# A change to a kernel

A Trainium2 kernel in Tile for eight cores. Each change is traced through the code before it is run; then its result is given, and at the end why.

## The inputs

From the reference program:

~~~python
kernel_name = 'mk_perceiver_d1_seqx_r2_034023'
~~~

The reference program's inputs, by name, type and shape, before any split over the cores:

~~~text
x: bfloat16 [32, 32, 512]
ctx_1024: bfloat16 [32, 257, 512]
L0_xattn_Wq: bfloat16 [512, 512]
L0_xattn_bq: bfloat16 [512]
L0_xattn_Wk: bfloat16 [512, 512]
L0_xattn_bk: bfloat16 [512]
L0_xattn_Wv: bfloat16 [512, 512]
L0_xattn_bv: bfloat16 [512]
L0_xattn_Wo: bfloat16 [512, 512]
L0_xattn_bo: bfloat16 [512]
L0_attn_Wqkv: bfloat16 [512, 512]
L0_attn_temp: bfloat16 [16, 1]
L0_attn_Wout: bfloat16 [512, 512]
L0_attn_bout: bfloat16 [512]
L0_ffn_q_w: bfloat16 [1024, 512]
L0_ffn_k_w: bfloat16 [1024, 512]
L0_ffn_v_w: bfloat16 [64, 512, 128]
L0_ffn_o_w: bfloat16 [64, 128, 512]
L0_ffn_sel_v_w: bfloat16 [64, 512]
L0_ffn_sel_o_w: bfloat16 [64, 512]
L0_ffn_route_scale: bfloat16 [1]
~~~

## The kernel

This version passes the check below.

~~~python
from concourse import mybir
F32 = mybir.dt.float32
BF = mybir.dt.bfloat16
I32 = mybir.dt.int32
ALU = mybir.AluOpType
ACTF = mybir.ActivationFunctionType
AX = mybir.AxisListType
ENG = mybir.EngineType
from concourse.libnrt import PhysicalAddress, TRN2_NUM_CORES_PER_NODE, get_dma_mask_from_physical, logical_to_physical_core_id
def chip_phys(arm):
    base = arm.logical - arm.logical % 8
    place = [logical_to_physical_core_id(c % TRN2_NUM_CORES_PER_NODE, arm.node_id_4, trn_type="TRN2") for c in range(base, base + 8)]
    return place
def input_shard_spec():
    b = ("core_a", "core_b", "hbm")
    return {"x": (b, None, None), "ctx_1024": (b, None, None), "L0_ffn_o_w": (None, None, "hbm")}
def kernel(tc, ins, outs):
    nc = tc.nc
    x, ctx = ins["x"], ins["ctx_1024"]
    out = outs[0]
    with (
        tc.sbuf_pool(name="sb", bufs=1) as sb,
        tc.sbuf_pool(name="wk", bufs=1) as wk,
        tc.sbuf_pool(name="w2p", bufs=3) as w2p,
        tc.sbuf_pool(name="big", bufs=19) as big,
        tc.psum_pool(name="pX", bufs=1) as pX,
        tc.psum_pool(name="pY", bufs=1) as pY,
        tc.manual_schedule(engines={ENG.PE, ENG.DVE, ENG.Activation, ENG.Pool, ENG.SP}),
    ):
        x_sb = sb.tile([128, 512], BF, name="x_sb")
        c_sb = sb.tile([32, 4, 512], BF, name="c_sb")
        bq4 = sb.tile([4, 128], BF, name="bq4")
        rows = sb.tile([1, 3, 512], BF, name="rows")
        tr_r = sb.tile([1, 17], BF, name="tr_r")
        nc.sync.dma_start(out=x_sb[:], in_=x[:, :, :].rearrange("b t d -> (b t) d"))
        nc.scalar.preload_act_table_set("natural_log_exp_and_others")
        nc.scalar.dma_start(out=c_sb[:], in_=ctx[:, 0:32, :].rearrange("b t d -> t b d"))
        nc.scalar.dma_start(out=bq4[:], in_=ins["L0_xattn_bq"][:].rearrange("(c p) -> c p", p=128))
        nc.scalar.dma_start(out=rows[:, 0, :], in_=ins["L0_xattn_bv"][:].rearrange("(a o) -> a o", a=1))
        wts = {}
        def load(key, n=4, pc=False):
            ts = []
            for g in range(n // 4):
                t = big.tile([128, 4, 512], BF, name="bigw")
                if pc:
                    nc.sync.dma_start(out=t[:].rearrange("p (a c) o -> p a c o", a=2),
                                      in_=ins[key][:, :].rearrange("(a p c) o -> p a c o", a=2, c=2))
                else:
                    nc.sync.dma_start(out=t[:], in_=ins[key][:, :].rearrange("(c p) o -> p c o", p=128)[:, 4 * g : 4 * g + 4, :])
                ts.append(t)
            wts[key] = ts[0] if n == 4 else ts
        load("L0_xattn_Wk", pc=True)
        load("L0_xattn_Wq", pc=True)
        load("L0_xattn_Wv", pc=True)
        load("L0_attn_Wqkv")
        load("L0_xattn_Wo")
        load("L0_attn_Wout")
        selw = sb.tile([128, 512], BF, name="selw")
        nc.sync.dma_start(out=selw[0:64, :], in_=ins["L0_ffn_sel_v_w"][:, :])
        nc.sync.dma_start(out=selw[64:128, :], in_=ins["L0_ffn_sel_o_w"][:, :])
        load("L0_ffn_q_w", 8)
        load("L0_ffn_k_w", 8)
        vw, ow = ins["L0_ffn_v_w"], ins["L0_ffn_o_w"]
        vts, ots = [], []
        for h in range(16):
            t = big.tile([128, 4, 4, 128], BF, name="bigw")
            nc.sync.dma_start(out=t[:].rearrange("p e (a c) q -> p (e a) (c q)", a=2),
                              in_=vw[4 * h : 4 * h + 4].rearrange("e (a p c) q -> p (e a) (c q)", a=2, c=2))
            vts.append(t)
        for h in range(8):
            t = big.tile([128, 8, 256], BF, name="bigw")
            nc.sync.dma_start(out=t[:], in_=ow[8 * h : 8 * h + 8, :, :].rearrange("e p d -> p e d"))
            ots.append(t)
        ident = sb.tile([128, 132], BF, name="ident")
        idn = ident[:, 0:128]
        bones = ident[:, 128:132]
        ones32 = sb.tile([128, 32], BF, name="ones32")
        nc.gpsimd.memset(ones32[:], 1.0)
        eps = sb.tile([128, 1], F32, name="eps")
        zw = sb.tile([128, 512], BF, name="zw")
        mask = sb.tile([128, 32], BF, name="mask")
        ones_r = sb.tile([1, 128], BF, name="ones_r")
        hsel = sb.tile([128, 4], F32, name="hsel")
        ordi = sb.tile([128, 8], I32, name="ordi")
        nc.vector.memset(zw[:], 0.0)
        nc.vector.memset(idn, 1.0)
        nc.vector.memset(eps[:], 1e-5)
        nc.vector.memset(mask[:], 0.0)
        nc.vector.memset(ones_r[:], 1.0)
        nc.gpsimd.affine_select(out=idn, in_=idn, compare_op=ALU.is_equal, fill=0.0, base=0,
                                pattern=[[-1, 128]], channel_multiplier=1)
        for b in range(4):
            nc.gpsimd.affine_select(out=mask[32 * b : 32 * b + 32, :], in_=mask[32 * b : 32 * b + 32, :],
                                    compare_op=ALU.is_ge, fill=-1e30, base=0, pattern=[[-1, 32]], channel_multiplier=1)
        nc.gpsimd.dma_start(out=rows[:, 1, :], in_=ins["L0_xattn_bo"][:].rearrange("(a o) -> a o", a=1))
        nc.gpsimd.dma_start(out=tr_r[:, 0:16], in_=ins["L0_attn_temp"][:, :].rearrange("h a -> a h"))
        nc.gpsimd.dma_start(out=tr_r[:, 16:17], in_=ins["L0_ffn_route_scale"][:].rearrange("(a o) -> a o", a=1))
        nc.gpsimd.dma_start(out=rows[:, 2, :], in_=ins["L0_attn_bout"][:].rearrange("(a o) -> a o", a=1))
        nc.gpsimd.memset(bones, 0.0)
        nc.gpsimd.memset(hsel[:], 0.0)
        for b in range(4):
            nc.gpsimd.memset(ident[32 * b : 32 * b + 32, 128 + b : 129 + b], 1.0)
            nc.gpsimd.memset(hsel[32 * b : 32 * b + 32, b : b + 1], 1.0)
        for e in range(8):
            nc.gpsimd.memset(ordi[:, e : e + 1], e)
        every = [sb.tile([128, 8, 256], BF, name=f"every{j}") for j in range(2)]
        for t in every:
            nc.gpsimd.memset(t[:], 0.0)
        gobn = [sb.tile([128, 2, 8, 4, 32], BF, name=f"gobn{g}") for g in range(4)]
        x2r = sb.tile([128, 2, 256], F32, name="x2r")
        with tc.collective(replica_groups=[list(range(8))], shared_outs=[t[:] for t in [*every, *gobn, x2r]], sems=7) as cc:
            resA = pX.tile([128, 512], F32, name="resA")
            resB = pY.tile([128, 512], F32, name="resB")
            res = [resA[:, 0:256], resB[:, 0:256]]
            spin_t = [resB]
            def spin(n):
                for _ in range(n):
                    nc.tensor.matmul(spin_t[0][:], lhsT=zw[:, 0:128], rhs=zw[:], start=True, stop=True)
            def copy(eng, o, i):
                if eng == "v":
                    nc.vector.tensor_copy(o, i)
                else:
                    nc.scalar.copy(o, i)
            def mm4(o, ls, rs, start=True, stop=True, skip=False):
                for c in range(4):
                    nc.tensor.matmul(o, lhsT=ls(c), rhs=rs(c), start=start and c == 0, stop=stop and c == 3,
                                     skip_group_check=skip)
            def halves(t):
                return [t[:, 0:256], t[:, 256:512]]
            def chunk(t, i):
                return t.rearrange("o (a p c) -> o a c p", a=2, c=2)[:, i // 2, i % 2, :]
            class LN:
                def __init__(self, srcs):
                    self.srcs = srcs
                    st = wk.tile([128, 2, 6], F32, name="st")
                    for a in range(2):
                        nc.vector.bn_stats(out=st[:, a, :], in_=srcs[a])
                    self.mv = wk.tile([128, 2], F32, name="mv")
                    nc.vector.bn_aggr(out=self.mv[:], in_=st[:])
                    self.nm = wk.tile([128, 1], F32, name="nmean")
                    nc.vector.tensor_scalar(self.nm[:], self.mv[:, 0:1], -1.0, None, ALU.mult)
                    lv = wk.tile([128, 1], F32, name="lv")
                    nc.scalar.activation(lv[:], self.mv[:, 1:2], ACTF.Ln, bias=eps[:])
                    self.rs = wk.tile([128, 1], F32, name="rstd")
                    nc.scalar.activation(self.rs[:], lv[:], ACTF.Exp, scale=-0.5)
                    self.h = [wk.tile([128, 256], BF, name=f"ln{a}") for a in range(2)]
                def norm(self):
                    nb = wk.tile([128, 1], F32, name="nb")
                    nc.scalar.activation(nb[:], self.nm[:], ACTF.Copy, scale=self.rs[:])
                    nc.scalar.activation(self.h[1][:], self.srcs[1], ACTF.Identity, scale=self.rs[:], bias=nb[:])
                    nc.vector.tensor_scalar(self.h[0][:], self.srcs[0], self.mv[:, 0:1], self.rs[:], ALU.subtract, ALU.mult)
                def to(self, dst, pv4):
                    for a in range(2):
                        for c in range(2):
                            nc.tensor.transpose(pv4[:, 2 * a + c, :], self.h[a][:].rearrange("t (p c) -> t c p", c=2)[:, c, :], idn)
                    nc.vector.tensor_copy(dst[:], pv4)
            with tc.psum_pool(name="pt", bufs=2) as pt:
                def transposes(dst, srcs):
                    p = pt.tile([128, 8, 128], BF, name="tp")
                    n = len(srcs)
                    for i, s in enumerate(srcs):
                        nc.tensor.transpose(p[:, i, :], s, idn)
                    def evacuate(eng):
                        pv = p[:, 0:n, :]
                        if len(dst.shape) == 4:
                            pv = pv.rearrange("p (a b) t -> p a b t", a=2)
                        copy(eng, dst, pv)
                    return evacuate
                selT = sb.tile([128, 4, 128], BF, name="selT")
                qkT = [sb.tile([128, 4, 8, 128], BF, name=f"qkT{j}") for j in range(2)]
                wqkvT = sb.tile([128, 4, 512], BF, name="wqkvT")
                woutT = sb.tile([128, 4, 512], BF, name="woutT")
                wq_n, wo_n = wts["L0_attn_Wqkv"], wts["L0_attn_Wout"]
                todo = []
                for c in (0, 2):
                    todo.append((wqkvT[:, c : c + 2, :].rearrange("p c (a b) -> p (c a) b", a=4),
                                 [chunk(wq_n[:, ob, :], cc) for cc in (c, c + 1) for ob in range(4)]))
                for c in (0, 2):
                    todo.append((woutT[:, c : c + 2, :].rearrange("p c (a b) -> p (c a) b", a=4),
                                 [wo_n[:, ob, 128 * cc : 128 * cc + 128] for cc in (c, c + 1) for ob in range(4)]))
                todo.append((selT[:], [chunk(selw[:], c) for c in range(4)]))
                for j, key in enumerate(("L0_ffn_q_w", "L0_ffn_k_w")):
                    for g in range(2):
                        for c in (0, 2):
                            todo.append((qkT[j][:, c : c + 2, 4 * g : 4 * g + 4, :],
                                         [chunk(wts[key][g][:, i, :], cc) for cc in (c, c + 1) for i in range(4)]))
                def fill(engs):
                    for e in engs:
                        transposes(*todo.pop(0))(e)
                with tc.psum_pool(name="ps1", bufs=1) as ps1:
                    s1 = [ps1.tile([128, 2, 512], F32, name=f"s1{i}") for i in range(2)]
                    Wk, Wv, Wq = (wts["L0_xattn_" + n] for n in ("Wk", "Wv", "Wq"))
                    def premask(r):
                        nc.tensor.matmul(s1[r // 2][:, r % 2, 0:128].rearrange("t (c k) -> t c k", c=4), lhsT=idn,
                                         rhs=mask[:].unsqueeze(1).broadcast_to([128, 4, 32]), start=True, stop=True)
                    spin(5)
                    ln1 = LN(halves(x_sb))
                    cT = sb.tile([128, 4, 128], BF, name="cT")
                    cps = pt.tile([128, 8, 128], BF, name="tp")
                    for b in range(4):
                        for c in range(4):
                            nc.tensor.transpose(cps[:, c, 32 * b : 32 * b + 32], chunk(c_sb[:, b, :], c), ident[0:32, 0:32])
                    nc.vector.tensor_copy(cT[:], cps[:, 0:4, :])
                    for a in range(2):
                        nc.vector.tensor_scalar(ln1.h[a][:], ln1.srcs[a], ln1.mv[:, 0:1], ln1.rs[:], ALU.subtract, ALU.mult)
                    for r in (1, 2, 3):
                        premask(r)
                    spin(3)
                    h1T = sb.tile([128, 4, 128], BF, name="h1T")
                    ln1.to(h1T, pt.tile([128, 8, 128], BF, name="tp")[:, 0:4, :])
                    kT = sb.tile([128, 4, 128], BF, name="kT")
                    for co in range(4):
                        mm4(s1[0][:, 0, 128 * co : 128 * co + 128], lambda c: Wk[:, c, 128 * co : 128 * co + 128], lambda c: cT[:, c, :])
                    nc.scalar.copy(kT[:], s1[0][:, 0, :])
                    nc.tensor.matmul(resA[:].rearrange("p (c t) -> p c t", c=4), lhsT=bq4[:],
                                     rhs=ident[0:4, 0:4].unsqueeze(2).broadcast_to([4, 4, 128]), start=True, stop=True)
                    for co in range(4):
                        cs = slice(128 * co, 128 * co + 128)
                        mm4(resA[:, cs], lambda c: Wq[:, c, cs], lambda c: h1T[:, c, :], start=False, skip=True)
                    premask(0)
                    qT = sb.tile([128, 4, 128], BF, name="qT")
                    nc.scalar.copy(qT[:], resA[:])
                    spin(1)
                    for g in range(2):
                        for c in range(4):
                            for b in range(4):
                                for r in (2 * g, 2 * g + 1):
                                    nc.tensor.matmul(s1[g][32 * b : 32 * b + 32, r % 2, 32 * c : 32 * c + 32],
                                                     lhsT=qT[32 * r : 32 * r + 32, c, 32 * b : 32 * b + 32],
                                                     rhs=kT[32 * r : 32 * r + 32, c, 32 * b : 32 * b + 32], start=False, stop=True,
                                                     tile_position=(32 * r, 32 * b), skip_group_check=True)
                    lg = [t[:, :, 0:128].rearrange("t r (c k) -> t r c k", c=4) for t in s1]
                    sh = [128, 2, 4, 32]
                    mx = wk.tile([128, 4, 4], F32, name="mx")
                    df = wk.tile([128, 4, 4, 32], F32, name="df")
                    ex = sb.tile([128, 4, 4, 32], BF, name="ex1")
                    at = sb.tile([128, 4, 4, 32], BF, name="at1")
                    exT = sb.tile([128, 4, 4, 32], BF, name="exT")
                    sm = wk.tile([128, 4, 4], F32, name="sm1")
                    rc = wk.tile([128, 4, 4], F32, name="rc1")
                    S = [slice(0, 2), slice(2, 4)]
                    nc.tensor.matmul(resA[:], lhsT=ones_r[:], rhs=rows[:, 0, :], start=True, stop=False)
                    mm4(resA[:], lambda c: cT[:, c, :], lambda c: Wv[:, c, :], start=False)
                    v_sb = sb.tile([128, 512], BF, name="v_sb")
                    for s in S:
                        nc.vector.tensor_reduce(mx[:, s, :], lg[s.start // 2], AX.X, ALU.max)
                    for s in S:
                        nc.vector.tensor_tensor(df[:, s], lg[s.start // 2], mx[:, s, :].unsqueeze(3).broadcast_to(sh), ALU.subtract)
                        nc.scalar.activation(ex[:, s], df[:, s], ACTF.Exp, scale=32 ** -0.5)
                    nc.scalar.copy(v_sb[:], resA[:])
                    fill("aa")
                    spin(1)
                    for a in range(2):
                        nc.tensor.matmul(res[a], lhsT=ones_r[:], rhs=rows[:, 1, 256 * a : 256 * a + 256], start=True, stop=False)
                        nc.tensor.matmul(res[a], lhsT=idn, rhs=halves(x_sb)[a], start=False, stop=False)
                    def half_sum(s):
                        nc.vector.tensor_reduce(sm[:, s, :], ex[:, s], AX.X, ALU.add)
                        nc.vector.reciprocal(rc[:, s, :], sm[:, s, :])
                    def half_norm(s):
                        nc.vector.tensor_tensor(at[:, s], ex[:, s], rc[:, s, :].unsqueeze(3).broadcast_to(sh), ALU.mult)
                    def half_tr(s):
                        nc.vector.transpose(exT[:, s].rearrange("p r c q -> p (r c q)"), at[:, s].rearrange("p r c k -> p (r c k)"))
                    half_sum(S[0])
                    half_norm(S[0])
                    half_sum(S[1])
                    half_tr(S[0])
                    half_norm(S[1])
                    half_tr(S[1])
                    ev = transposes(*todo.pop(0))
                    for r in range(4):
                        for c in range(4):
                            for b in range(4):
                                h = 4 * c + r
                                nc.tensor.matmul(s1[b // 2][32 * r : 32 * r + 32, b % 2, 128 + 32 * c : 160 + 32 * c],
                                                 lhsT=v_sb[32 * b : 32 * b + 32, 32 * h : 32 * h + 32],
                                                 rhs=exT[32 * b : 32 * b + 32, r, c, :], start=True, stop=True,
                                                 tile_position=(32 * b, 32 * r), skip_group_check=True)
                    ev2 = transposes(*todo.pop(0))
                    oT = sb.tile([128, 4, 128], BF, name="oT")
                    oTv = oT[:].rearrange("p c (b q) -> p c b q", b=4)
                    for i, eng in enumerate("va"):
                        copy(eng, oTv[:, :, 2 * i : 2 * i + 2], s1[i][:, :, 128:256].rearrange("p b (c q) -> p c b q", c=4))
                    ev("v")
                    ev2("a")
                    Wo = wts["L0_xattn_Wo"]
                    for a in range(2):
                        mm4(res[a], lambda c: oT[:, c, :], lambda c: Wo[:, c, 256 * a : 256 * a + 256], start=False)
                with tc.psum_pool(name="pm", bufs=3, reuse_waits="tile") as pm, tc.psum_pool(name="ph", bufs=1, reuse_waits="tile") as ph:
                    def ph_tile(spinning):
                        t = ph.tile([128, 512], F32, name="hT")
                        spin_t[0] = t
                        return t[:] if spinning else t[:].bitcast(BF)[:, 0:512].rearrange("p (i t) -> p i t", i=4)
                    smp = pm.tile([128, 512], F32, name="mm")
                    tbp = smp[:, 32:49]
                    nc.tensor.matmul(tbp, lhsT=ones_r[:], rhs=tr_r[:], start=True, stop=True)
                    trb = sb.tile([128, 17], F32, name="trb")
                    nc.scalar.copy(trb[:], tbp)
                    hselt = sb.tile([128, 4, 4], F32, name="hselt")
                    nc.gpsimd.tensor_tensor(hselt[:], trb[:, 0:16].rearrange("p (c h) -> p c h", c=4),
                                            hsel[:].unsqueeze(1).broadcast_to([128, 4, 4]), ALU.mult)
                    ph_tile(True)
                    ln2 = LN(res)
                    fill("v")
                    ln2.norm()
                    fill("va")
                    h2T = sb.tile([128, 4, 128], BF, name="h2T")
                    ln2.to(h2T, ph_tile(False))
                    ph_tile(True)
                    wnat = pm.tile([128, 512], F32, name="mm")
                    mm4(wnat[:], lambda c: h2T[:, c, :], lambda c: wqkvT[:, c, :])
                    w2n = sb.tile([128, 512], BF, name="w2n")
                    nc.scalar.activation(w2n[:], wnat[:], ACTF.Square)
                    wp = pm.tile([128, 4, 128], F32, name="mm")
                    ssp = smp[:, 0:16]
                    for co in range(4):
                        mm4(wp[:, co, :], lambda c: wqkvT[:, c, 128 * co : 128 * co + 128], lambda c: h2T[:, c, :])
                    w2T = sb.tile([128, 4, 128], BF, name="w2T")
                    nc.scalar.activation(w2T[:], wp[:], ACTF.Square)
                    wpc = wk.tile([128, 4, 128], BF, name="wpc")
                    nc.scalar.copy(wpc[:], wp[:])
                    for c in range(4):
                        nc.tensor.matmul(ssp[:, 4 * c : 4 * c + 4], lhsT=w2n[:, 128 * c : 128 * c + 128], rhs=bones, start=True, stop=True)
                    l2p = smp[:, 16:32]
                    ssm = wk.tile([128, 16], F32, name="ssm")
                    nc.vector.tensor_scalar(ssm[:], ssp, 1e-24, None, ALU.max)
                    rn = wk.tile([128, 16], F32, name="rn")
                    nc.vector.reciprocal(rn[:], ssm[:])
                    R = wk.tile([128, 16, 4], BF, name="R")
                    nc.vector.tensor_tensor(R[:].rearrange("p (c b) h -> p c b h", c=4),
                                            rn[:].rearrange("p (c b) -> p c b", c=4).unsqueeze(3).broadcast_to([128, 4, 4, 4]),
                                            hselt[:].unsqueeze(2).broadcast_to([128, 4, 4, 4]), ALU.mult)
                    spin(3)
                    for c in range(4):
                        for b in range(4):
                            nc.tensor.matmul(l2p[32 * b : 32 * b + 32, 4 * c : 4 * c + 4], lhsT=w2T[:, c, 32 * b : 32 * b + 32],
                                             rhs=R[:, 4 * c + b, :], start=True, stop=True, skip_group_check=True)
                    nm = wk.tile([128, 1], F32, name="nm")
                    nc.vector.tensor_reduce(nm[:], l2p, AX.X, ALU.max, negate=True)
                    e2 = wk.tile([128, 16], F32, name="e2")
                    s2 = wk.tile([128, 1], F32, name="s2")
                    nc.scalar.activation(e2[:], l2p, ACTF.Exp, bias=nm[:], accum_out=s2[:])
                    e2r = sb.tile([128, 16, 32], BF, name="e2r")
                    for g in range(2):
                        gs = slice(8 * g, 8 * g + 8)
                        nc.scalar.activation(e2r[:, gs, :], l2p[:, gs].unsqueeze(2).broadcast_to([128, 8, 32]), ACTF.Exp, bias=nm[:])
                    r2 = wk.tile([128, 1], F32, name="r2")
                    nc.vector.reciprocal(r2[:], s2[:])
                    br = wk.tile([128, 4], BF, name="br")
                    nc.vector.tensor_scalar(br[:], bones, r2[:], None, ALU.mult)
                    Pib = wk.tile([128, 16, 4], BF, name="Pib")
                    nc.vector.tensor_tensor(Pib[:], e2[:].unsqueeze(2).broadcast_to([128, 16, 4]),
                                            br[:].unsqueeze(1).broadcast_to([128, 16, 4]), ALU.mult)
                    idr = wk.tile([128, 128], BF, name="idr")
                    nc.vector.tensor_scalar(idr[:], idn, r2[:], None, ALU.mult)
                    fill("a")
                    spin(2)
                    sd = smp[:, 64:80]
                    dd = smp[:, 80:96]
                    for dst, w in ((sd, None), (dd, w2n)):
                        for c in range(4):
                            for r in range(4):
                                h = 4 * c + r
                                nc.tensor.matmul(dst[32 * r : 32 * r + 32, 4 * c : 4 * c + 4],
                                                 lhsT=w[:, 32 * h : 32 * h + 32] if w else ones32[:], rhs=Pib[:, h, :],
                                                 start=True, stop=True, tile_position=(0, 32 * r), skip_group_check=True)
                    pib = pm.tile([128, 4, 128], F32, name="mm")
                    for c in range(4):
                        nc.tensor.matmul(pib[:, c, :], lhsT=e2r[:, 4 * c : 4 * c + 4, :].rearrange("t h d -> t (h d)"), rhs=idr[:],
                                         start=True, stop=True)
                    for a in range(2):
                        nc.tensor.matmul(res[a], lhsT=ones_r[:], rhs=rows[:, 2, 256 * a : 256 * a + 256], start=False, stop=False, skip_group_check=True)
                    fill("aa")
                    se = wk.tile([128, 16], F32, name="se")
                    den = wk.tile([128, 16], F32, name="den")
                    rden = wk.tile([128, 16], F32, name="rden")
                    coef = wk.tile([128, 16], F32, name="coef")
                    o2T = sb.tile([128, 4, 128], BF, name="o2T")
                    wc = wk.tile([128, 4, 128], F32, name="wc")
                    nc.vector.tensor_scalar(se[:], sd, 1e-8, None, ALU.add)
                    nc.vector.tensor_tensor(den[:], dd, se[:], ALU.add)
                    nc.vector.reciprocal(rden[:], den[:])
                    nc.vector.scalar_tensor_tensor(coef[:], se[:], -1.0, rden[:], ALU.mult, ALU.mult)
                    def scaled(eng, dst, src, g):
                        eng.tensor_tensor(dst.rearrange("p c (b n) -> p (c b) n", b=4), src.rearrange("p c (b n) -> p (c b) n", b=4),
                                                coef[:, 8 * g : 8 * g + 8].unsqueeze(2).broadcast_to([128, 8, 32]), ALU.mult)
                    for g, eng in enumerate((nc.vector, nc.gpsimd)):
                        scaled(eng, wc[:, 2 * g : 2 * g + 2, :], wpc[:, 2 * g : 2 * g + 2, :], g)
                    for g in range(2):
                        s = slice(2 * g, 2 * g + 2)
                        nc.vector.tensor_tensor(o2T[:, s, :], pib[:, s, :], wc[:, s, :], ALU.mult)
                    for g in range(2):
                        for a in range(2):
                            for c in (2 * g, 2 * g + 1):
                                nc.tensor.matmul(res[a], lhsT=o2T[:, c, :], rhs=woutT[:, c, 256 * a : 256 * a + 256],
                                                 start=False, stop=c == 3, skip_group_check=True)
                    ln3 = LN(res)
                    fill("v")
                    spin(1)
                    ln3.norm()
                    fill("va")
                    h3T = sb.tile([128, 4, 128], BF, name="h3T")
                    ln3.to(h3T, ph_tile(False))
                    zp = pm.tile([128, 16, 8], F32, name="mm")
                    mm4(zp[:], lambda c: h3T[:, c, :], lambda c: selT[:, c, :])
                    ez = wk.tile([128, 16, 8], F32, name="ez")
                    nc.scalar.activation(ez[:], zp[:], ACTF.Exp, scale=-1.0)
                    gate = sb.tile([128, 16, 8], F32, name="gate")
                    a_ = wk.tile([128, 16, 8], F32, name="ra")
                    nc.vector.tensor_scalar(a_[:], ez[:], 2.4e17, 1.0, ALU.min, ALU.add)
                    la = wk.tile([128, 16, 8], F32, name="rla")
                    nc.scalar.activation(la[:], a_[:], ACTF.Ln)
                    sg = wk.tile([128, 16, 8], F32, name="rsg")
                    nc.scalar.activation(sg[:], la[:], ACTF.Exp, scale=-1.0)
                    def route(j):
                        s = slice(8 * j, 8 * j + 8)
                        sh = [128, 8, 8]
                        def tl(nm, shape=sh, dt=F32):
                            return wk.tile(shape, dt, name=f"{nm}{j}")
                        def bc(t):
                            return t[:].unsqueeze(2).broadcast_to(sh)
                        key = tl("rkey")
                        nc.vector.tensor_scalar(key[:].bitcast(I32), a_[:, s, :].bitcast(I32), -8, None, ALU.bitwise_and)
                        yield
                        nc.vector.tensor_tensor(key[:].bitcast(I32), key[:].bitcast(I32),
                                                ordi[:].unsqueeze(1).broadcast_to(sh), ALU.bitwise_or)
                        yield
                        m1, m2 = tl("rm1", [128, 8]), tl("rm2", [128, 8])
                        f1, f2 = tl("rf1"), tl("rf2")
                        nc.vector.tensor_reduce(m1[:], key[:], AX.X, ALU.min)
                        yield
                        nc.vector.tensor_tensor(f1[:], key[:], bc(m1), ALU.is_equal)
                        yield
                        k2 = tl("rk2")
                        nc.vector.scalar_tensor_tensor(k2[:], f1[:], 1e30, key[:], ALU.mult, ALU.add)
                        yield
                        nc.vector.tensor_reduce(m2[:], k2[:], AX.X, ALU.min)
                        yield
                        nc.vector.tensor_tensor(f2[:], key[:], bc(m2), ALU.is_le)
                        sm_, pm_, q_ = tl("rsm", [128, 8]), tl("rpm", [128, 8]), tl("rq", [128, 8])
                        nc.vector.tensor_tensor(sm_[:], m1[:], m2[:], ALU.add)
                        yield
                        nc.vector.tensor_tensor(pm_[:], m1[:], m2[:], ALU.mult)
                        G = tl("rG")
                        nc.vector.tensor_tensor(G[:], f2[:], sg[:, s, :], ALU.mult)
                        yield
                        nc.vector.scalar_tensor_tensor(sm_[:], pm_[:], 1e-9, sm_[:], ALU.mult, ALU.max)
                        yield
                        nc.vector.reciprocal(q_[:], sm_[:])
                        yield
                        nc.vector.scalar_tensor_tensor(q_[:], q_[:], trb[:, 16:17], pm_[:], ALU.mult, ALU.mult)
                        yield
                        nc.vector.tensor_tensor(gate[:, s, :], G[:], bc(q_), ALU.mult)
                        yield
                    for _ in zip(route(0), route(1)):
                        pass
                    x2f = sb.tile([128, 512], F32, name="x2f")
                    for a in range(2):
                        nc.scalar.copy(x2f[:, 256 * a : 256 * a + 256], res[a])
                    qkh = [sb.tile([128, 8, 128], BF, name=f"qk{j}") for j in range(2)]
                    def proj(j, g):
                        p = pm.tile([128, 4, 128], F32, name="mm")
                        for i in range(4):
                            mm4(p[:, i, :], lambda c: qkT[j][:, c, 4 * g + i, :], lambda c: h3T[:, c, :])
                        copy("a", qkh[j][:, 4 * g : 4 * g + 4, :], p[:])
                    for j in range(2):
                        for g in range(2):
                            proj(j, g)
                            fill("a"[: len(todo)])
                    assert not todo
            with (
                tc.psum_pool(name="pc", bufs=1, reuse_waits="tile") as pc,
                tc.psum_pool(name="pv", bufs=2, reuse_waits="tile") as pv,
            ):
                vg = sb.tile([128, 8, 128], BF, name="vg")
                nv = [0]
                vb3 = pY.tile([128, 512], F32, name="resB")
                def v_head(h, then=None, mid=None):
                    acc = w2p.tile([128, 4, 128], F32, name="vacc")
                    for g in range(2):
                        p = vb3 if nv[0] % 3 == 2 else pv.tile([128, 512], F32, name="vps")
                        nv[0] += 1
                        mm4(p[:], lambda c: h3T[:, c, :], lambda c: vts[2 * h + g][:, :, c, :])
                        if g == 0 and then:
                            then()
                        if g == 1 and mid:
                            mid()
                        for i in range(4):
                            e = 4 * g + i
                            gsc = gate[:, h, e : e + 1]
                            src = p[:, 128 * i : 128 * i + 128]
                            slot = (0, 1, 0, 1, 2, 3, 0, 1)[e]
                            dst = acc[:, slot, :]
                            if e in (0, 4, 5):
                                nc.scalar.activation(dst, src, ACTF.Copy, scale=gsc)
                            elif e == 1:
                                nc.vector.tensor_scalar(dst, src, gsc, None, ALU.mult)
                            else:
                                nc.vector.scalar_tensor_tensor(dst, src, gsc, dst, ALU.mult, ALU.add)
                    nc.gpsimd.tensor_tensor(acc[:, 0:2, :], acc[:, 0:2, :], acc[:, 2:4, :], ALU.add)
                    nc.gpsimd.tensor_tensor(vg[:, h, :], acc[:, 0, :], acc[:, 1, :], ALU.add)
                GA = sb.tile([128, 8, 8, 32], BF, name="GA")
                GT = sb.tile([128, 8, 8, 32], BF, name="GT")
                gobc = sb.tile([128, 8, 8, 4, 32], BF, name="gobc")
                def ga(h):
                    nc.vector.tensor_tensor(GA[:, h, :, :], ex3[:, h, :].unsqueeze(1).broadcast_to([128, 8, 32]),
                                            gp[:, h, :].unsqueeze(2).broadcast_to([128, 8, 32]), ALU.mult)
                def gt(g):
                    s = slice(2 * g, 2 * g + 2)
                    nc.vector.transpose(GT[:, s].rearrange("p h e k -> p (h e k)"), GA[:, s].rearrange("p h e k -> p (h e k)"))
                def ctx_pair(g, engs):
                    ps = [pc.tile([128, 2, 256], F32, name=f"cx{b}") for b in range(4)]
                    for i in range(2):
                        h = 2 * g + i
                        for b in range(4):
                            nc.tensor.matmul(ps[b][:, i, :], lhsT=vg[32 * b : 32 * b + 32, h, :],
                                             rhs=GT[32 * b : 32 * b + 32, h].rearrange("p e q -> p (e q)"),
                                             start=True, stop=True, tile_position=(32 * b, 0), skip_group_check=True)
                    for b in range(4):
                        copy(engs[b], gobc[:, 2 * g : 2 * g + 2, :, b, :].rearrange("p h e q -> p (h e) q"),
                             ps[b][:].rearrange("p h (e q) -> p (h e) q", e=8))
                lg3 = pc.tile([128, 2, 256], F32, name="cx0")[:, 0, :].rearrange("t (h k) -> t h k", h=8)
                def logits3():
                    for h in range(8):
                        for b in range(4):
                            nc.tensor.matmul(lg3[32 * b : 32 * b + 32, h, :], lhsT=qkh[0][:, h, 32 * b : 32 * b + 32],
                                             rhs=qkh[1][:, h, 32 * b : 32 * b + 32], start=True, stop=True, skip_group_check=True)
                ex3 = wk.tile([128, 8, 32], BF, name="ex3")
                def softmax3():
                    mx3 = wk.tile([128, 8], F32, name="mx3")
                    nc.vector.tensor_reduce(mx3[:], lg3, AX.X, ALU.max)
                    df3 = wk.tile([128, 8, 32], F32, name="df3")
                    nc.vector.tensor_tensor(df3[:], lg3, mx3[:].unsqueeze(2).broadcast_to([128, 8, 32]), ALU.subtract)
                    return df3
                def exp3():
                    nc.scalar.activation(ex3[:], df3[0][:], ACTF.Exp, scale=128 ** -0.5)
                df3 = []
                v_head(0, logits3, lambda: df3.append(softmax3()))
                v_head(1, None, exp3)
                sm3 = wk.tile([128, 8], F32, name="sm3")
                nc.vector.tensor_reduce(sm3[:], ex3[:], AX.X, ALU.add)
                rc3 = wk.tile([128, 8], F32, name="rc3")
                nc.vector.reciprocal(rc3[:], sm3[:])
                gp = wk.tile([128, 8, 8], BF, name="gp")
                nc.vector.tensor_tensor(gp[:], gate[:, 8:16, :], rc3[:].unsqueeze(2).broadcast_to([128, 8, 8]), ALU.mult)
                v_head(2)
                ga(0)
                ga(1)
                v_head(3)
                gt(0)
                v_head(4)
                ctx_pair(0, "avaa")
                ga(2)
                ga(3)
                v_head(5)
                gt(1)
                v_head(6)
                ctx_pair(1, "avaa")
                ga(4)
                ga(5)
                v_head(7)
                gt(2)
                ga(6)
                ga(7)
                gt(3)
                mine = [t[:, 0, :] for t in every]
                vb4 = pv.tile([128, 512], F32, name="vps")
                pieces = [(0, 0, 256), (1, 0, 128), (1, 128, 256)]
                accs = [res[0], vb3[:, 0:128], vb4[:, 0:128]]
                def o_head(j, h):
                    side, a, b = pieces[j]
                    for e in range(8):
                        lhs = gobn[h // 2][:, h % 2, e] if side else gobc[:, h, e]
                        nc.tensor.matmul(accs[j], lhsT=lhs.rearrange("p b q -> p (b q)"), rhs=ots[h][:, e, a:b],
                                         start=h == 0 and e == 0, stop=h == 7 and e == 7, skip_group_check=True)
                def stage_out(j):
                    side, a, b = pieces[j]
                    nc.vector.tensor_tensor(mine[side][:, a:b], accs[j], x2r[:, side, a:b], ALU.add)
                def arms():
                    for arm in tc.SwitchCoreId([ENG.Pool]):
                        chip = [PhysicalAddress.from_phys(p) for p in chip_phys(arm)]
                        yield arm.logical % 8, chip
                def route_to(src, dst):
                    return dict(pid=dst.pnc, routing_id=dst.rid, dma_engine_mask=get_dma_mask_from_physical(src.phys, dst.phys))
                def engines(src, dst):
                    return bin(get_dma_mask_from_physical(src.phys, dst.phys)).count("1")
                o_head(0, 0)
                o_head(0, 1)
                ctx_pair(2, "avaa")
                o_head(0, 2)
                o_head(0, 3)
                ctx_pair(3, "avav")
                for rank, chip in arms():
                    me, near, p = chip[rank], chip[rank ^ 1], rank % 2
                    for g in range(4):
                        cc.remote_dma(gobn[g][:], gobc[:, 2 * g : 2 * g + 2], remote_sem=cc.sems[2 + g], **route_to(me, near))
                    for side, dst in enumerate((me, near)):
                        half = p if side == 0 else 1 - p
                        cc.remote_dma(x2r[:, side, :], x2f[:, 256 * half : 256 * half + 256], remote_sem=cc.sems[6], **route_to(me, dst))
                    for g in range(4):
                        cc.wait_inc(cc.sems[2 + g], engines(near, me), acquire=[gobn[g][:]])
                    cc.wait_inc(cc.sems[6], engines(me, me) + engines(near, me), acquire=[x2r[:]])
                for h in range(4, 8):
                    o_head(0, h)
                stage_out(0)
                for h in range(8):
                    o_head(1, h)
                    if h < 7:
                        o_head(2, h)
                stage_out(1)
                o_head(2, 7)
                stage_out(2)
                for rank, chip in arms():
                    if rank:
                        for side, a, b in pieces:
                            cc.remote_dma(every[side][:, rank, a:b], mine[side][:, a:b], remote_sem=cc.sems[side], **route_to(chip[rank], chip[0]))
                    else:
                        for side in (0, 1):
                            cc.wait_inc(cc.sems[side], (side + 1) * sum(engines(c, chip[0]) for c in chip[1:]), acquire=[every[side][:]])
                for side in (0, 1):
                    for p in (0, 1):
                        rows_of = out[:, :, 256 * p : 256 * p + 256].rearrange("(i q b) t d -> q (b t) i d", i=4, q=2)[p ^ side]
                        (nc.sync, nc.scalar)[p].dma_start(out=rows_of, in_=every[side][:].rearrange("t (i q) d -> q t i d", q=2)[p])
~~~

## The check

Each version is built for the chip and then run in the instruction-level simulator with its race detector on. The run must end, and the outputs must be finite and agree with the reference within bounds. A version can fail by a data race, a semaphore race, a deadlock, NaN or inf, wrong values, a read of memory that it has not written, or a refusal by the build. The simulator fills memory that was never written with NaN and refuses most reads of bytes that still belong to an earlier tile. Tile gives a tile its slot at its first write; tiles of one tag take their slots in the order in which the code first writes them, while other ready work may be reordered; a deadlock over slots is found when the kernel is built.

## Change 1, to the kernel above

~~~diff
--- before.py
+++ after.py
@@ -234,10 +234,7 @@
                     mx = wk.tile([128, 4, 4], F32, name="mx")
                     df = wk.tile([128, 4, 4, 32], F32, name="df")
                     ex = sb.tile([128, 4, 4, 32], BF, name="ex1")
-                    at = sb.tile([128, 4, 4, 32], BF, name="at1")
                     exT = sb.tile([128, 4, 4, 32], BF, name="exT")
-                    sm = wk.tile([128, 4, 4], F32, name="sm1")
-                    rc = wk.tile([128, 4, 4], F32, name="rc1")
                     S = [slice(0, 2), slice(2, 4)]
                     nc.tensor.matmul(resA[:], lhsT=ones_r[:], rhs=rows[:, 0, :], start=True, stop=False)
                     mm4(resA[:], lambda c: cT[:, c, :], lambda c: Wv[:, c, :], start=False)
@@ -248,25 +245,18 @@
                         nc.vector.tensor_tensor(df[:, s], lg[s.start // 2], mx[:, s, :].unsqueeze(3).broadcast_to(sh), ALU.subtract)
                         nc.scalar.activation(ex[:, s], df[:, s], ACTF.Exp, scale=32 ** -0.5)
                     nc.scalar.copy(v_sb[:], resA[:])
-                    fill("aa")
-                    spin(1)
+                    ev = transposes(*todo.pop(0))
                     for a in range(2):
                         nc.tensor.matmul(res[a], lhsT=ones_r[:], rhs=rows[:, 1, 256 * a : 256 * a + 256], start=True, stop=False)
                         nc.tensor.matmul(res[a], lhsT=idn, rhs=halves(x_sb)[a], start=False, stop=False)
-                    def half_sum(s):
-                        nc.vector.tensor_reduce(sm[:, s, :], ex[:, s], AX.X, ALU.add)
-                        nc.vector.reciprocal(rc[:, s, :], sm[:, s, :])
-                    def half_norm(s):
-                        nc.vector.tensor_tensor(at[:, s], ex[:, s], rc[:, s, :].unsqueeze(3).broadcast_to(sh), ALU.mult)
-                    def half_tr(s):
-                        nc.vector.transpose(exT[:, s].rearrange("p r c q -> p (r c q)"), at[:, s].rearrange("p r c k -> p (r c k)"))
-                    half_sum(S[0])
-                    half_norm(S[0])
-                    half_sum(S[1])
-                    half_tr(S[0])
-                    half_norm(S[1])
-                    half_tr(S[1])
-                    ev = transposes(*todo.pop(0))
+                    for s in S:
+                        nc.vector.transpose(exT[:, s].rearrange("p r c q -> p (r c q)"), ex[:, s].rearrange("p r c k -> p (r c k)"))
+                    ev("v")
+                    sT = pt.tile([128, 8, 128], BF, name="tp")[:].rearrange("p a b -> p (a b)").bitcast(F32).rearrange("p (b c q) -> p b c q", b=4, c=4)
+                    for r in range(4):
+                        for b in range(4):
+                            nc.tensor.matmul(sT[32 * r : 32 * r + 32, b], lhsT=ones32[32 * b : 32 * b + 32, :], rhs=exT[32 * b : 32 * b + 32, r],
+                                             start=True, stop=True, tile_position=(32 * b, 32 * r), skip_group_check=True)
                     for r in range(4):
                         for c in range(4):
                             for b in range(4):
@@ -275,13 +265,14 @@
                                                  lhsT=v_sb[32 * b : 32 * b + 32, 32 * h : 32 * h + 32],
                                                  rhs=exT[32 * b : 32 * b + 32, r, c, :], start=True, stop=True,
                                                  tile_position=(32 * b, 32 * r), skip_group_check=True)
-                    ev2 = transposes(*todo.pop(0))
+                    sums = wk.tile([128, 4, 4, 32], F32, name="sums")
                     oT = sb.tile([128, 4, 128], BF, name="oT")
-                    oTv = oT[:].rearrange("p c (b q) -> p c b q", b=4)
-                    for i, eng in enumerate("va"):
-                        copy(eng, oTv[:, :, 2 * i : 2 * i + 2], s1[i][:, :, 128:256].rearrange("p b (c q) -> p c b q", c=4))
-                    ev("v")
-                    ev2("a")
+                    oTv = oT[:].rearrange("p c (b q) -> p b c q", b=4)
+                    for i in range(2):
+                        bs = slice(2 * i, 2 * i + 2)
+                        nc.scalar.copy(sums[:, bs], sT[:, bs])
+                        nc.vector.tensor_tensor(oTv[:, bs], s1[i][:, :, 128:256].rearrange("p b (c q) -> p b c q", c=4), sums[:, bs], ALU.divide)
+                    fill("a")
                     Wo = wts["L0_xattn_Wo"]
                     for a in range(2):
                         mm4(res[a], lambda c: oT[:, c, :], lambda c: Wo[:, c, 256 * a : 256 * a + 256], start=False)
@@ -583,6 +574,16 @@
                     return dict(pid=dst.pnc, routing_id=dst.rid, dma_engine_mask=get_dma_mask_from_physical(src.phys, dst.phys))
                 def engines(src, dst):
                     return bin(get_dma_mask_from_physical(src.phys, dst.phys)).count("1")
+                def publish(side):
+                    for rank, chip in arms():
+                        if rank:
+                            for a, b in [q[1:] for q in pieces if q[0] == side]:
+                                cc.remote_dma(every[side][:, rank, a:b], mine[side][:, a:b], remote_sem=cc.sems[side], **route_to(chip[rank], chip[0]))
+                        else:
+                            cc.wait_inc(cc.sems[side], (side + 1) * sum(engines(c, chip[0]) for c in chip[1:]), acquire=[every[side][:]])
+                    for p in (0, 1):
+                        rows_of = out[:, :, 256 * p : 256 * p + 256].rearrange("(i q b) t d -> q (b t) i d", i=4, q=2)[p ^ side]
+                        (nc.sync, nc.scalar)[p].dma_start(out=rows_of, in_=every[side][:].rearrange("t (i q) d -> q t i d", q=2)[p])
                 o_head(0, 0)
                 o_head(0, 1)
                 ctx_pair(2, "avaa")
@@ -602,6 +603,7 @@
                 for h in range(4, 8):
                     o_head(0, h)
                 stage_out(0)
+                publish(0)
                 for h in range(8):
                     o_head(1, h)
                     if h < 7:
@@ -609,14 +611,4 @@
                 stage_out(1)
                 o_head(2, 7)
                 stage_out(2)
-                for rank, chip in arms():
-                    if rank:
-                        for side, a, b in pieces:
-                            cc.remote_dma(every[side][:, rank, a:b], mine[side][:, a:b], remote_sem=cc.sems[side], **route_to(chip[rank], chip[0]))
-                    else:
-                        for side in (0, 1):
-                            cc.wait_inc(cc.sems[side], (side + 1) * sum(engines(c, chip[0]) for c in chip[1:]), acquire=[every[side][:]])
-                for side in (0, 1):
-                    for p in (0, 1):
-                        rows_of = out[:, :, 256 * p : 256 * p + 256].rearrange("(i q b) t d -> q (b t) i d", i=4, q=2)[p ^ side]
-                        (nc.sync, nc.scalar)[p].dma_start(out=rows_of, in_=every[side][:].rearrange("t (i q) d -> q t i d", q=2)[p])
+                publish(1)
~~~

### Trace

1. The hunks, in order.
 - Hunk 1 drops the tiles `at1`, `sm1`, `rc1`.
 - Hunk 2 drops `fill("aa")`, `spin(1)` and the half_sum/half_norm/half_tr chain. It transposes `ex` straight into `exT`, moves `ev` earlier, takes a `tp` tile as `sT`, and adds 16 matmuls with `ones32` into it.
 - Hunk 3 drops `ev2`, adds the `sums` tile (2 KiB per partition), copies `sT` into it, divides `s1` by it into `oT`, and adds `fill("a")`.
 - Hunk 4 adds `publish(side)`: `SwitchCoreId` arms, remote DMAs, `cc.sems[0]` and `cc.sems[1]`, and output DMAs on SP and Activation.
 - Hunks 5 and 6 call `publish(0)` after `stage_out(0)` and `publish(1)` after `stage_out(2)`, and remove the old tail.

2. Does moving the normalisation keep the arithmetic? The 32x32 block transpose gives exT[32b+k, r, c, q] = ex[32b+q, r, c, k]. The ones matmul sums over k, so every one of the 32 partitions 32r.. of sT[., b, c, q] holds the softmax denominator of batch b, head 4c+r, query q. `s1` holds the unnormalised output at [32r+d, b, c, q]. The quotient is the attention output. Masked entries are exp of a huge negative number, 0; the maximum entry gives 1, so no denominator is 0. This closes.

3. Are the operands of the divide legal? `s1[i]` is in PSUM, and `sums[:, bs]` is an SBUF copy made by ScalarE, so there is only one PSUM input, as the PSUM page asks of VectorE. Both inputs and the output have shape [128, 2, 4, 32]; i=0 covers b=0,1 and i=1 covers b=2,3, matching `s1[b // 2]`. Whether the builder takes `ALU.divide` in `tensor_tensor` is not shown; the Trainium skill mentions DIVIDE only for the reciprocal. Nothing printed refuses it.

4. Is the view of `sT` right? A `tp` tile has 8*128 bf16 = 2048 bytes; bitcast to F32 it has 512 elements = 4*4*32. That is exactly one PSUM bank. sT[., b] is 128 fp32 columns: b=0 at 0..127, b=3 at 384..511. All four b share that bank.

5. Do the `tp` slots (bufs=2) still turn over? First writes go: cps, the ln1.to tile, the `ev` tile, sT, the `fill("a")` tile. The ev tile waits for cps (read by the cT copy); sT waits for the ln1 tile (read by the h1T copy); the fill tile waits for the ev tile, evacuated by `ev("v")`, issued before sT is created. No cycle. PSUM is 1+1+2+4 = 8 banks, then 1+1+2+3+1 = 8, as before.

6. The `todo` count. The list has 2+2+1+8 = 13 entries. The changed code takes 2 in the ps1 part (wqkvT c=0 and c=2). After ln2, "v" and "va" take woutT twice and selT. Then "a", "aa", "v", "va" take six, up to k g0 c=2, which makes 11. In the proj loop the first two `fill("a"[: len(todo)])` take the last two, k g1. proj(0,0) needs q g0 (entries 6, 7), proj(0,1) q g1 (8, 9), proj(1,0) k g0 (10, 11), proj(1,1) k g1 (12, 13), the last filled after proj(0,1). wnat needs wqkvT, the output projection needs woutT, zp needs selT: all present. `assert not todo` holds.

7. Who writes `ones32` and `exT` before the ones matmul? `nc.gpsimd.memset(ones32[:], 1.0)` at the start, and the two vector transposes, covering r 0..1 and 2..3. Both precede in code and Tile draws the dependencies. `v_sb` is unchanged.

8. How do the 16 new matmuls meet one another on the tensor engine? First trip r=0: b=0 has `tile_position=(0, 0)`, b=1 (32, 0), b=2 (64, 0), b=3 (96, 0). All four write partitions 0..31 of sT, at columns 0, 128, 256 and 384 of one bank. Middle trip r=2: row tiles 0, 32, 64, 96 write partitions 64..95 of the same bank. Last trip r=3 does likewise on 96..127. So four different row tiles in succession write one bank x quadrant, with no instruction of another engine between them.

9. Does PE queue order make that safe? The tensor engine page says matmuls in distinct row groups run concurrently, with starts about 4 ns apart. Each here streams 128 columns, so b=1 is writing while b=0 still writes. The PSUM page says different row tiles may not access the same bank at once, that software must prevent it, and that two such writes into one bank x quadrant raise the collision error at 4 or more fp32 columns. Disjoint columns do not help, since the conflict is by bank x quadrant. Between two TensorE instructions Tile gives queue order only, which does not cover row tiles.

10. Do the older tiled matmuls share this pattern? The logits write `s1[g][..., r % 2, ...]` with row tile 32r, and within a g the two r go to separate 2 KiB banks. The attention output writes `s1[b // 2][..., b % 2, ...]` with row tile 32b: four b, four banks. `ctx_pair` has a tile `cx{b}` per row tile. sd and dd use row tile 0 only. So `sT` is the only place where row tiles share a bank. The question of step 8 stays open against the code: nothing separates the four writes.

11. `has_written` in sT: each matmul has start=True and nothing accumulates, so clearing the bits costs nothing. Data would be right but for the collision.

12. `publish(0)`: side 0 has one piece (0, 256), and rank 0 waits for 1 * the sum of engines; side 1 has two pieces and waits for 2 * the sum. Counts agree with the pieces. Pool blocks there on rank 0, but no later Pool work feeds the peers' side 0, which comes from their own stage_out(0). The Activation and SP output DMAs wait for `every[0]`; after them only PE matmuls and VectorE adds remain before `publish(1)`. No cycle. The output reads of `every[0]` are not followed by writes to it, and the peers write slots 1..7 while rank 0 writes slot 0.

13. Space: 2 KiB for sums against about 1.1 KiB removed; small growth.

14. Weighing. Arithmetic, slots, the todo list and the split publication all close. The divide's acceptance is an unseen detail. The standing fault is `sT`: row tiles 0, 32, 64 and 96 writing one bank x quadrant concurrently, on every trip of r and on every schedule, since the matmuls are adjacent on one queue. The forecast is a PSUM bank conflict between tensor-engine writes, reported as a data race.

Verdict before the run: it fails with a data race (chance of passing: 12 in 100).

### Result

The version failed with a data race.

~~~text
concourse.bass_interp.WorkerRaceCondition: Worker process crashed during simulation: 1 (exit code 1), 2 (exit code 1), 3 (exit code 1), 4 (exit code 1), 5 (exit code 1), 6 (exit code 1), 7 (exit code 1), 8 (exit code 1)
Worker 1 raised bass_rust.PsumBankConflict: PSUM bank conflict (core 0): PE WRITE(tp_459) and the earlier PE WRITE(tp_459) both use PSUM bank 3, partitions 0-31, and nothing orders them: the earlier instruction is PE instruction #296 and engine PE is only synchronized with PE instructions through #270. PSUM collision: two Tensor Engine matmuls from different row tiles (stationary operands at SBUF partitions 0 and 32, tiling mode 32x32) write the same PSUM bank quadrant (partitions 0-31 and 0-31) without ordering. The PE array runs different row tiles of one tiling mode concurrently; on trn2 th [cut]
Prior Instruction I-460 :  PE Matmult wait:S[DVE_88]>=18 out=[dt.float32@tp_459_set:[[512, 32], [1, 128]]] in=[dt.bfloat16@exT_429_set:[[512, 32], [1, 128]], dt.bfloat16@ones32_196_set:[[32, 32], [1, 32]]] start_tensor_calc=True stop_tensor_calc=True tile_size=(32, 32) tile_position=(0, 0) ldweights=False  layer=timed_kernel
Current Instruction I-461 :  PE Matmult out=[dt.float32@tp_459_set+128:[[512, 32], [1, 128]]] in=[dt.bfloat16@exT_429_set+16384:[[512, 32], [1, 128]], dt.bfloat16@ones32_196_set+1024:[[32, 32], [1, 32]]] start_tensor_calc=True stop_tensor_calc=True tile_size=(32, 32) tile_position=(32, 0) ldweights=False  layer=timed_kernel
Prior Instruction Traceback:
File "kernel.py", line 258, in kernel
nc.tensor.matmul(sT[32 * r : 32 * r + 32, b], lhsT=ones32[32 * b : 32 * b + 32, :], rhs=exT[32 * b : 32 * b + 32, r],
~~~

## Trying a fix

Steps 8 and 9 found this. I-460 and I-461 are the r=0 trips b=0 and b=1, row tiles at SBUF partitions 0 and 32, both writing tp_459 in bank 3, partitions 0-31. Each row tile needs its own bank; columns 256:384 of the four s1 banks supply that.

~~~diff
--- before.py
+++ after.py
@@ -253,8 +253,8 @@
                         nc.vector.transpose(exT[:, s].rearrange("p r c q -> p (r c q)"), ex[:, s].rearrange("p r c k -> p (r c k)"))
                     ev("v")
-                    sT = pt.tile([128, 8, 128], BF, name="tp")[:].rearrange("p a b -> p (a b)").bitcast(F32).rearrange("p (b c q) -> p b c q", b=4, c=4)
+                    sT = [t[:, :, 256:384].rearrange("p b (c q) -> p b c q", c=4) for t in s1]
                     for r in range(4):
                         for b in range(4):
-                            nc.tensor.matmul(sT[32 * r : 32 * r + 32, b], lhsT=ones32[32 * b : 32 * b + 32, :], rhs=exT[32 * b : 32 * b + 32, r],
+                            nc.tensor.matmul(sT[b // 2][32 * r : 32 * r + 32, b % 2], lhsT=ones32[32 * b : 32 * b + 32, :], rhs=exT[32 * b : 32 * b + 32, r],
                                              start=True, stop=True, tile_position=(32 * b, 32 * r), skip_group_check=True)
                     for r in range(4):
@@ -271,5 +271,5 @@
                     for i in range(2):
                         bs = slice(2 * i, 2 * i + 2)
-                        nc.scalar.copy(sums[:, bs], sT[:, bs])
+                        nc.scalar.copy(sums[:, bs], sT[i])
                         nc.vector.tensor_tensor(oTv[:, bs], s1[i][:, :, 128:256].rearrange("p b (c q) -> p b c q", c=4), sums[:, bs], ALU.divide)
                     fill("a")
~~~

Row tile 32b now writes sums only into bank b of s1, as the attention output does, in columns 256:384 that nothing later uses. The logits are consumed before exT exists, and no group there accumulates afterwards. PSUM stays at eight banks and one tp tile fewer turns over. The divide's numerics and the split publish have not yet been seen to pass, so some risk remains. Chance of passing: 82 in 100.

The patched version stopped with an error in the simulator.

~~~text
concourse.bass_interp.WorkerFailure: Worker process crashed during simulation: 1 (exit code 1), 2 (exit code 1), 3 (exit code 1), 4 (exit code 1), 5 (exit code 1), 6 (exit code 1), 7 (exit code 1), 8 (exit code 1)
Worker 1 raised NotImplementedError: DVE TensorTensor wait:S[Activation_88]>=8 out=[dt.bfloat16@oT_540_set:[[512, 128], [32, 2], [128, 4], [1, 32]]] in=[dt.float32@s10_269_set+128:[[1024, 128], [512, 2], [1, 128]], dt.float32@sums_539_set:[[512, 128], [1, 256]]] op=AluOpType.divide  update:S[DVE_88]++1 layer=timed_kernel: divide has no VectorE implementation on trn2 (neuron-cc rejects it); use GpSimd
(The other workers' errors are in this exception's `raised`, and on stderr.)
~~~

### A second try, on top of the first

The run shows the first fault gone: the conflict on tp_459 is no longer reported, and the simulator has reached the operation behind the sum matmuls. A second fault that the first one hid now shows. The new message names the TensorTensor writing oT_540, with inputs s10_269 in PSUM and sums_539 in SBUF, and says that divide has no VectorE implementation on trn2. That is the i=0 trip of the line with `ALU.divide`, which change 1 added; i=1 would meet the same refusal, and no other printed line divides. The message's hint of GpSimd does not fit here, because s1 is in PSUM, which GpSimd cannot read. A repair can supply the quotient from VectorE operations: `nc.vector.reciprocal` of the sums into `sums`, then `ALU.mult`, the pair that the earlier softmax used.

~~~diff
--- before.py
+++ after.py
@@ -271,6 +271,6 @@
                     for i in range(2):
                         bs = slice(2 * i, 2 * i + 2)
-                        nc.scalar.copy(sums[:, bs], sT[i])
-                        nc.vector.tensor_tensor(oTv[:, bs], s1[i][:, :, 128:256].rearrange("p b (c q) -> p b c q", c=4), sums[:, bs], ALU.divide)
+                        nc.vector.reciprocal(sums[:, bs], sT[i])
+                        nc.vector.tensor_tensor(oTv[:, bs], s1[i][:, :, 128:256].rearrange("p b (c q) -> p b c q", c=4), sums[:, bs], ALU.mult)
                     fill("a")
                     Wo = wts["L0_xattn_Wo"]
~~~

VectorE reads one PSUM input in each instruction, and `sums` holds fp32 reciprocals of denominators that are at least about 1, so the product is the wanted quotient. Shapes, slots and space are unchanged, and the reciprocal and the multiply are on one engine with a dependency that Tile draws. What stays unseen is everything after `oT`, above all the split `publish` with its count per side; step 12 finds that sound. Chance of passing: 86 in 100.

The patched version passed the check.

The run confirms that the build, the race detector and the bounds accept the patched version; it was not run on a chip. The patch cures both faults: each row tile writes its own bank, and VectorE no longer divides. It gives up ScalarE's copy of the sums, so the reciprocals and the products all sit on VectorE. The ones matmuls and the split publication stay, though no run tested either alone.

## Why change 1 failed

The deciding rule is that different row tiles may not write one PSUM bank and quadrant at the same time, and that software must prevent it. It stands in the Trainium skill's page "PSUM — Partial Sum Buffer". Before the change the sums came from `tensor_reduce` on VectorE, and the attention-output matmuls gave each row tile its own bank through `s1[b // 2]` and `b % 2`.

The second fault has its own rule, which the second message states: VectorE has no divide for a TensorTensor on trn2. A quotient of two tensors there needs a reciprocal and a product. The old softmax kept to that with `nc.vector.reciprocal` and `ALU.mult`.

A chip would be harmed by the shared bank: the PSUM page measured error 1004 for such writes at 4 or more fp32 columns per matmul, and these have 128.

The trace in hindsight. Steps 8 and 9 decided the first failure, and step 4's single bank is confirmed.

Step 12 is false in "Pool blocks there on rank 0": by default `cc.wait_inc` executes nothing and holds no engine; this core's later accesses to `every[side]` wait for the count. Its counts, 1 and 2 times the sum, are right. The patched version keeps `publish(0)` and `publish(1)` and passes.

Step 3 raised the right doubt about `ALU.divide` but let it go with "Nothing printed refuses it". The build let the line through, and the simulator refused it once the race was gone. Step 14 then counted it as "an unseen detail", although it was a second fault that would have failed the version alone.

To carry over. When matmuls with different row positions in `tile_position` are added, work out the bank and partition quadrant of each output; different row tiles that may run at the same time must not share a bank and quadrant, and disjoint columns and queue order do not separate them. A bank for each row tile does. Check also that the engine has each newly used operation: on trn2 VectorE takes a reciprocal and a product in place of a tensor divide.
